# A change to a kernel

A Trainium2 kernel in Tile for eight cores. Each change is traced through the code before it is run; then its result is given, and at the end why.

## The inputs

From the reference program:

~~~python
kernel_name = 'mk_recurrent_d1_jaxref_r8_307a46'
~~~

The reference program's inputs, by name, type and shape, before any split over the cores:

~~~text
L0_attn_x: bfloat16 [2, 2048, 128]
L0_attn_cpe1_w: bfloat16 [128, 1, 3]
L0_attn_cpe1_b: bfloat16 [128]
L0_attn_norm1_g: bfloat16 [128]
L0_attn_norm1_b: bfloat16 [128]
L0_attn_in_w: bfloat16 [128, 128]
L0_attn_in_b: bfloat16 [128]
L0_attn_actp_w: bfloat16 [128, 128]
L0_attn_actp_b: bfloat16 [128]
L0_attn_dwc_w: bfloat16 [128, 1, 3]
L0_attn_dwc_b: bfloat16 [128]
L0_attn_qk_w: bfloat16 [128, 256]
L0_attn_qk_b: bfloat16 [256]
L0_attn_lepe_w: bfloat16 [128, 1, 3]
L0_attn_lepe_b: bfloat16 [128]
L0_attn_out_w: bfloat16 [128, 128]
L0_attn_out_b: bfloat16 [128]
L0_attn_cpe2_w: bfloat16 [128, 1, 3]
L0_attn_cpe2_b: bfloat16 [128]
L0_attn_norm2_g: bfloat16 [128]
L0_attn_norm2_b: bfloat16 [128]
L0_attn_fc1_w: bfloat16 [128, 512]
L0_attn_fc1_b: bfloat16 [512]
L0_attn_fc2_w: bfloat16 [512, 128]
L0_attn_fc2_b: bfloat16 [128]
L0_ffn_Wg: bfloat16 [8, 128]
L0_ffn_W1: bfloat16 [8, 256, 128]
L0_ffn_W2: bfloat16 [8, 256, 128]
L0_ffn_W3: bfloat16 [8, 128, 256]
~~~

## The kernel

This version passes the check below.

~~~python
import contextlib
import numpy as np
import ml_dtypes
import concourse.bass as bass
import concourse.tile as tile
from concourse import mybir
from concourse.libnrt import PhysicalAddress, get_dma_mask_from_physical, logical_to_physical_core_id
BF = mybir.dt.bfloat16
F32 = mybir.dt.float32
ACTF = mybir.ActivationFunctionType
OP = mybir.AluOpType
NB = ml_dtypes.bfloat16
C_ID, C_CEN, C_J = 0, 128, 256
KC = 258
C_HM, C_HM2, C_F9, C_E9, C_P0 = 0, 128, 272, 400, 528
KD = 784
def input_shard_spec():
    return {}
def _const_tables():
    t = np.zeros((128, KC), np.float32)
    u = np.zeros((128, KD), np.float32)
    p = np.arange(128)
    t[:, C_ID:C_ID + 128] = np.eye(128)
    t[:, C_CEN:C_CEN + 128] = np.eye(128) - 1.0 / 128
    t[:, C_J] = 1.0 / 128
    same = (p[:, None] // 8) == (p[None, :] // 8)
    u[:, C_HM:C_HM + 128] = same
    u[:, C_HM2:C_HM2 + 128] = same / 2048.0
    u[:, C_HM2 + 128:C_HM2 + 144] = (p[:, None] // 8 == np.arange(16)[None, :]) / 2048.0
    u[p, C_F9 + p % 8] = 1.0
    u[:, C_E9 + 8] = 1.0
    u[0, C_P0:C_P0 + 128] = 1.0
    u[1, C_P0 + 128:C_P0 + 256] = 1.0
    return t.astype(NB), u.astype(NB)
def _ptabs():
    t = np.zeros((8, 72, 144), np.float32)
    w = np.zeros((8, 3, 520), np.float32)
    for me in range(8):
        for r in range(8):
            if r // 4 != me // 4:
                continue
            for i in range(8):
                t[me, r * 9 + i, i:128:8] = 1.0
            t[me, r * 9 + 8, 128:144] = 1.0
        w[me, 0, :] = 1.0
        w[me, 1, 4] = 1.0 if me % 4 == 0 else 0.0
        w[me, 2, 515] = 1.0 if me % 4 == 3 else 0.0
    return t.astype(NB), w.astype(NB)
def _edge():
    t = np.zeros((8, 128, 5), np.float32)
    for me in range(8):
        l, r = me % 4 == 0, me % 4 == 3
        t[me, :, 0] = 0.0 if l else 1.0
        t[me, :, 1] = 0.0 if r else 1.0
        t[me, :, 2:5] = 1e-5
        if l:
            t[me, 0:4, 2] = 1e35
            t[me, 0:3, 3] = 1e35
        if r:
            t[me, 4:8, 2] = 1e35
            t[me, 125:128, 4] = 1e35
    return t
def kernel(tc, ins, outs):
    nc = tc.nc
    A = lambda k: ins["L0_attn_" + k]
    x_in = A("x")[:, :, :].rearrange("b n c -> (b n) c")
    od = outs[0][:, :, :].rearrange("b n c -> (b n) c")
    c1, c2 = _const_tables()
    t72, tind = _ptabs()
    ctab = nc.inline_tensor(c1, name="ctab")
    dtab = nc.inline_tensor(c2, name="dtab")
    ptab = nc.inline_tensor(t72, name="ptab")
    itab = nc.inline_tensor(tind, name="itab")
    btab = nc.inline_tensor(_edge(), name="btab")
    wscr = nc.dram_tensor("wscr", [8, 512], BF)
    with contextlib.ExitStack() as ctx:
        sb = ctx.enter_context(tc.sbuf_pool(name="sb", bufs=1))
        wk = ctx.enter_context(tc.sbuf_pool(name="wk", bufs=10))
        psb = ctx.enter_context(tc.psum_pool(name="psb", bufs=2))
        pex = ctx.enter_context(tc.psum_pool(name="pex", bufs=2))
        pey = ctx.enter_context(tc.psum_pool(name="pey", bufs=2))
        pacc = ctx.enter_context(tc.psum_pool(name="pacc", bufs=1))
        T = lambda name, shape, dt=BF: sb.tile(shape, dt, name=name)
        V, S, P, G, Y = nc.vector, nc.scalar, nc.tensor, nc.gpsimd, nc.sync
        def ring(pool, tag):
            def alloc(dt=F32):
                n = 512 if dt == F32 else 1024
                return pool.tile([128, n], dt, name="ps_" + tag, tag=tag)
            return alloc
        PB, P1, P2 = ring(psb, "b"), ring(pex, "e"), ring(pey, "f")
        turn = [0]
        def PX(dt=F32):
            turn[0] += 1
            return (P1, P2)[turn[0] % 2](dt)
        wall = T("wall", [128, 8, 768])
        all72 = T("all72", [72, 128])
        every = T("every", [128, 7, 2, 256])
        ctx.enter_context(tc.manual_schedule())
        cc = ctx.enter_context(tc.collective(replica_groups=[list(range(8))], shared_outs=[wall[:], all72[:], every[:]], sems=4))
        xa = T("xa", [128, 2, 2, 128])
        xh = T("xh", [128, 128])
        edge = T("edge", [128, 5], F32)
        pt72 = T("pt72", [72, 144])
        ind = T("ind", [128, 520])
        con = T("con", [128, KC])
        con2 = T("con2", [128, KD])
        wdB = T("wdB", [128, 128, 3])
        inw = T("inw", [128, 128])
        actw = T("actw", [128, 128])
        qkw = T("qkw", [128, 256])
        wg = T("wg", [128, 128])
        w1o = T("w1o", [128, 2, 128])
        w2o = T("w2o", [128, 2, 128])
        w3o = T("w3o", [128, 256])
        outw = T("outw", [128, 128])
        f1w = T("f1w", [128, 512])
        f2w = T("f2w", [128, 4, 128])
        fc1c = T("fc1c", [128, 4])
        f1bc = T("f1bc", [128, 4], F32)
        qk2 = T("qk2", [128, 256])
        fin2 = T("fin2", [128, 2, 128])
        finb = T("finb", [128, 2, 128], F32)
        ones = T("ones", [128, 264])
        hl = T("hl", [128, 128])
        wtok = T("wtok", [128, 4, 128])
        names = [("cpe1_w", 3), ("cpe1_b", 1), ("dwc_w", 3), ("dwc_b", 1), ("norm1_g", 1), ("norm1_b", 1), ("in_b", 1),
                 ("lepe_w", 3), ("cpe2_w", 3), ("actp_b", 1), ("lepe_b", 1), ("out_b", 1), ("cpe2_b", 1), ("norm2_g", 1), ("norm2_b", 1)]
        at, o = {}, 0
        for n, w in names:
            at[n] = (o, w)
            o += w
        prm = T("prm", [128, o])
        prf = T("prf", [128, o], F32)
        col16 = lambda n: prm[:, at[n][0]:at[n][0] + 1]
        col = lambda n: prf[:, at[n][0]:at[n][0] + 1]
        tap = lambda n, k: prf[:, at[n][0] + k:at[n][0] + k + 1]
        def lp(eng, n):
            o, w = at[n]
            src = A(n)[:, :, :].rearrange("c o k -> c (o k)") if w == 3 else A(n)[:].rearrange("(c o) -> c o", o=1)
            eng.dma_start(out=prm[:, o:o + w], in_=src)
        zz = T("zz", [128, 128])
        epsb = T("epsb", [128, 1], F32)
        warm = T("warm", [128, 1], F32)
        V.memset(zz[:], 0.0)
        V.memset(wg[:], 0.0)
        V.memset(epsb[:], 1e-5)
        V.memset(xh[:], 0.0)
        pid = Y.partition_id()
        Y.dma_start(out=xa[:], in_=x_in[bass.ds(pid * 512, 512), :].rearrange("(c p j) d -> p c j d", c=2, j=2))
        S.dma_start(out=con[:], in_=ctab[:, :])
        lp(S, "cpe1_w")
        S.dma_start(out=wg[0:8, :], in_=ins["L0_ffn_Wg"][:, :])
        S.activation(out=warm[:], in_=epsb[:], func=ACTF.Sqrt)
        Y.dma_start(out=xh[0:4, :], in_=x_in[bass.ds((pid * 512 + 4092) % 4096, 4), :])
        Y.dma_start(out=xh[4:8, :], in_=x_in[bass.ds((pid * 512 + 512) % 4096, 4), :])
        for n in ("cpe1_b", "norm1_g", "dwc_w", "dwc_b", "norm1_b", "in_b", "out_b", "lepe_w", "cpe2_w", "cpe2_b", "norm2_g"):
            lp(G, n)
        V.memset(ind[:], 0.0)
        V.memset(qk2[:], 0.0)
        V.memset(qk2[0:2, :], 1.0)
        Y.dma_start(out=w1o[:], in_=ins["L0_ffn_W1"][bass.ds(pid, 1), :, :].rearrange("o (p j) d -> p (o j) d", j=2))
        Y.dma_start(out=edge[:], in_=btab[bass.ds(pid, 1), :, :].rearrange("o p k -> (o p) k"))
        Y.dma_start(out=w2o[:], in_=ins["L0_ffn_W2"][bass.ds(pid, 1), :, :].rearrange("o (p j) d -> p (o j) d", j=2))
        Y.dma_start(out=w3o[:], in_=ins["L0_ffn_W3"][bass.ds(pid, 1), :, :].rearrange("o d h -> (o d) h"))
        Y.dma_start(out=wdB[:].rearrange("p c k -> p (c k)"), in_=A("dwc_w")[:, :, :].rearrange("c o k -> (o) (c k)").broadcast_to([128, 384]))
        Y.dma_start(out=inw[:], in_=A("in_w")[:, :])
        Y.dma_start(out=ind[0:3, :], in_=itab[bass.ds(pid, 1), :, :].rearrange("o p k -> (o p) k"))
        Y.dma_start(out=qkw[:], in_=A("qk_w")[:, :])
        Y.dma_start(out=qk2[0:1, :], in_=A("qk_b")[None, :])
        Y.dma_start(out=con2[:], in_=dtab[:, :])
        Y.dma_start(out=actw[:], in_=A("actp_w")[:, :])
        Y.dma_start(out=pt72[:], in_=ptab[bass.ds(pid, 1), :, :].rearrange("o p k -> (o p) k"))
        lp(Y, "actp_b")
        lp(Y, "lepe_b")
        ident = con[:, C_ID:C_ID + 128]
        cen = con[:, C_CEN:C_CEN + 128]
        half = T("half", [128, 8], F32)
        m1 = T("m1", [128, 1], F32)
        mv = T("mv", [128, 5, 2], F32)
        V.memset(half[:], -0.5)
        V.memset(m1[:], -1.0)
        V.memset(mv[:, 4, :], 1.0)
        V.memset(ones[:], 1.0)
        V.memset(hl[:], 0.0)
        V.memset(wtok[:], 0.0)
        pfs = [pacc.tile([128, 512], F32, name=f"pf{c}") for c in range(2)]
        pfc = [p[:, 0:256] for p in pfs]
        def keep(k):
            for _ in range(k):
                P.matmul(pfc[0][:, 0:128], lhsT=zz[:], rhs=zz[:], start=True, stop=True, skip_group_check=True)
        def diag(D, base, n):
            for k in range(3):
                G.tensor_scalar(out=D[k][:], in0=base, scalar1=tap(n, k), scalar2=1.0, op0=OP.mult, op1=OP.mult)
        D1c, D1, DL, D2c, D2 = ([T(f"{n}{k}", [128, 128]) for k in range(3)] for n in ("D1c", "D1", "DL", "D2c", "D2"))
        keep(30)
        oB = at["lepe_w"][0]
        cx = at["cpe2_w"][0] + 1
        V.tensor_copy(out=prf[:, 0:3:2], in_=prm[:, 0:3:2])
        V.tensor_scalar(out=prf[:, 1:2], in0=prm[:, 1:2], scalar1=1.0, scalar2=None, op0=OP.add)
        for k in range(3):
            V.tensor_scalar(out=D1c[k][:], in0=cen, scalar1=tap("cpe1_w", k), scalar2=None, op0=OP.mult)
            S.activation(out=D1[k][:], in_=ident, func=ACTF.Identity, scale=tap("cpe1_w", k))
        st = T("st", [128, 5, 6], F32)
        for cj in range(4):
            V.bn_stats(out=st[:, cj, :], in_=xa[:, cj // 2, cj % 2, :])
        pxr = PX(BF)
        for cj in range(4):
            P.transpose(pxr[:, cj * 128:(cj + 1) * 128], xa[:, cj // 2, cj % 2, :], ident)
        xr = T("xr", [128, 520])
        S.copy(out=xr[:, 0:256], in_=pxr[:, 0:256])
        pgt = PB(BF)
        P.transpose(pgt[:, 0:128], wg[:], ident)
        P.transpose(pgt[:, 128:256], xh[:], ident)
        S.copy(out=xr[:, 256:512], in_=pxr[:, 256:512])
        wgT = T("wgT", [128, 8])
        S.copy(out=wgT[:], in_=pgt[:, 0:8])
        S.copy(out=xr[:, 512:520], in_=pgt[:, 128:136])
        keep(3)
        pca, pcb = PB(), PB()
        P.matmul(pca[:, 0:256], lhsT=cen, rhs=xr[:, 0:256], start=True, stop=True)
        P.matmul(pcb[:, 0:264], lhsT=cen, rhs=xr[:, 256:520], start=True, stop=True)
        pb = PX()
        P.matmul(pb[:, 8:16], lhsT=cen, rhs=wgT[:], start=True, stop=True)
        P.matmul(pb[:, 0:1], lhsT=cen, rhs=col16("cpe1_b"), start=True, stop=True)
        for cj in range(4):
            V.bn_aggr(out=mv[:, cj, :], in_=st[:, cj, :])
        V.bn_stats(out=st[0:8, 4, :], in_=xh[0:8, :])
        sd = T("sd", [128, 5], F32)
        S.activation(out=sd[:, 0:4], in_=mv[:, 0:4, 1], func=ACTF.Sqrt, bias=epsb[:])
        V.bn_aggr(out=mv[0:8, 4, :], in_=st[0:8, 4, :])
        rsb = T("rsb", [128, 5])
        rs0 = T("rs0", [128, 4], F32)
        xc = T("xc", [128, 520])
        S.copy(out=xc[:, 0:256], in_=pca[:, 0:256])
        with nc.allow_low_precision("scale"):
            V.reciprocal(out=rsb[:, 0:4], in_=sd[:, 0:4])
        S.activation(out=sd[:, 4:5], in_=mv[:, 4:5, 1], func=ACTF.Sqrt, bias=edge[:, 2:3])
        S.copy(out=xc[:, 256:520], in_=pcb[:, 0:264])
        bb = T("bb", [128, 16], F32)
        wgc = T("wgc", [128, 16])
        V.tensor_copy(out=wgc[:, 0:8], in_=pb[:, 8:16])
        V.tensor_copy(out=bb[:, 0:1], in_=pb[:, 0:1])
        V.reciprocal(out=rs0[:], in_=sd[:, 0:4])
        V.tensor_tensor(out=wgc[:, 8:16], in0=pb[:, 8:16], in1=wgc[:, 0:8], op=OP.subtract)
        hf = T("hf", [128, 5], F32)
        V.tensor_scalar(out=hf[:], in0=prm[:, 4:9], scalar1=0.5, scalar2=None, op0=OP.mult)
        keep(4)
        psa, psc = PB(), pfs[1]
        for j in range(2):
            P.matmul(psa[:, 128 * j:128 * j + 128], lhsT=rsb[:, j:j + 1].broadcast_to([128, 128]), rhs=ident, start=True, stop=True)
        for j in range(2):
            P.matmul(psc[:, 128 * j:128 * j + 128], lhsT=rsb[:, 2 + j:3 + j].broadcast_to([128, 128]), rhs=ident, start=True, stop=True)
        with nc.allow_low_precision("scale"):
            V.reciprocal(out=rsb[:, 4:5], in_=sd[:, 4:5])
        P.matmul(psc[:, 256:264], lhsT=rsb[:, 4:5].broadcast_to([128, 128]), rhs=ident[:, 0:8], start=True, stop=True)
        pg = PX()
        for cj in range(4):
            P.matmul(pg[:, cj * 16:cj * 16 + 16], lhsT=xr[:, cj * 128:cj * 128 + 128], rhs=wgc[:], start=True, stop=True)
        xn = T("xn", [128, 520])
        xnv = [xn[:, 4 + 256 * c:260 + 256 * c].rearrange("q (p j) -> q j p", j=2) for c in range(2)]
        v3 = lambda a: a.rearrange("q (j p) -> q j p", j=2)
        V.tensor_tensor(out=xnv[0], in0=v3(xc[:, 0:256]), in1=v3(psa[:, 0:256]), op=OP.mult)
        c1x, c1r = v3(xc[:, 256:512]), v3(psc[:, 0:256])
        V.tensor_tensor(out=xnv[1][:, :, 0:4], in0=c1x[:, :, 0:4], in1=c1r[:, :, 0:4], op=OP.mult)
        for o, c in ((0, 0), (4, 516)):
            V.tensor_tensor(out=xn[:, c:c + 4], in0=xc[:, 512 + o:516 + o], in1=psc[:, 256 + o:260 + o], op=OP.mult)
        V.tensor_tensor(out=xnv[1][:, :, 4:128], in0=c1x[:, :, 4:128], in1=c1r[:, :, 4:128], op=OP.mult)
        lg2 = T("lg2", [128, 4, 16], F32)
        wsum = T("wsum", [128, 1], F32)
        V.tensor_copy(out=lg2[:].rearrange("p a b -> p (a b)"), in_=pg[:, 0:64])
        V.reduce_sum(out=wsum[:], in_=hf[:, 0:3], axis=mybir.AxisListType.X)
        inwk = [T(f"inwk{k}", [128, 128]) for k in range(3)]
        wmine = T("wmine", [128, 768])
        pw12 = PX(BF)
        for j in range(2):
            P.transpose(pw12[:, j * 128:(j + 1) * 128], w1o[:, j, :], ident)
        for j in range(2):
            P.transpose(pw12[:, 256 + j * 128:384 + j * 128], w2o[:, j, :], ident)
        S.copy(out=wmine[:, 0:512], in_=pw12[:, 0:512])
        ch1 = [(1, 262), (263, 256)]
        ycs = T("ycs", [128, 520])
        sq = T("sq", [128, 520])
        py1 = []
        def conv1(ci):
            c0, n = ch1[ci]
            py = PB()
            py1.append(py)
            for k in range(3):
                P.matmul(py[:, 0:n], lhsT=D1c[k][:], rhs=xn[:, c0 - 1 + k:c0 - 1 + k + n], start=(k == 0), stop=(k == 2))
            S.activation(out=sq[:, c0:c0 + n], in_=py[:, 0:n], func=ACTF.Square, bias=bb[:, 0:1])
        conv1(0)
        pbi = PX()
        P.matmul(pbi[:, 0:1], lhsT=inw[:], rhs=col16("norm1_b"), start=True, stop=True)
        V.tensor_tensor(out=bb[:, 1:2], in0=pbi[:, 0:1], in1=col16("in_b"), op=OP.add)
        pw3 = PX(BF)
        w3v = w3o[:].rearrange("d (p j) -> d j p", j=2)
        for j in range(2):
            P.transpose(pw3[:, j * 128:(j + 1) * 128], w3v[:, j, :], ident)
        V.tensor_copy(out=wmine[:, 512:768], in_=pw3[:, 0:256])
        V.tensor_tensor(out=inwk[0][:], in0=inw[:], in1=wdB[:, :, 0], op=OP.mult)
        cc.remote_dma_broadcast_einops(wall[:], wmine[:], remote_sem=cc.sems[0], repeat="R p f -> S p R f")
        cc.wait_inc(cc.sems[0], 16, acquire=[wall[:]])
        conv1(1)
        lg = T("lg", [128, 4, 8], F32)
        srt = T("srt", [128, 4, 8], F32)
        s12 = T("s12", [128, 4], F32)
        dl = T("dl", [128, 4, 8], F32)
        msk = T("msk", [128, 4, 8], F32)
        th = T("th", [128, 4, 8], F32)
        G.tensor_scalar(out=hl[:, 0:1], in0=bb[:, 1:2], scalar1=wsum[:], scalar2=hf[:, 3:4], op0=OP.mult, op1=OP.add)
        G.tensor_scalar(out=hl[:, 1:3], in0=hf[:, 0:3:2], scalar1=bb[:, 1:2], scalar2=-1.0, op0=OP.mult, op1=OP.mult)
        for k in range(1, 3):
            G.tensor_tensor(out=inwk[k][:], in0=inw[:], in1=wdB[:, :, k], op=OP.mult)
        G.tensor_tensor(out=lg[:], in0=lg2[:, :, 0:8], in1=lg2[:, :, 8:16], op=OP.add)
        G.tensor_tensor(out=lg[:], in0=lg[:], in1=rs0[:].unsqueeze(2).broadcast_to([128, 4, 8]), op=OP.mult)
        G.tensor_copy(out=prf[:, oB:oB + 6], in_=prm[:, oB:oB + 6])
        G.tensor_copy(out=prf[:, 3:11], in_=prm[:, 3:11])
        diag(DL, ident, "lepe_w")
        G.tensor_scalar(out=prf[:, cx:cx + 1], in0=prf[:, cx:cx + 1], scalar1=1.0, scalar2=1.0, op0=OP.add, op1=OP.mult)
        xn1 = T("xn1", [128, 520])
        xi = T("xi", [128, 520])
        act = T("act", [128, 520])
        def var_cols(sqt, pc):
            pv = PX()
            for i, (c, a, b) in enumerate(pc):
                P.matmul(pv[:, i:i + 1], lhsT=sqt[:, c:c + 128], rhs=con[:, C_J:C_J + 1], start=True, stop=True)
            return pv
        def spread(rr, pc, alloc):
            pB = alloc()
            o = 0
            for i, (c, a, b) in enumerate(pc):
                P.matmul(pB[:, o:o + b - a], lhsT=rr[:, i:i + 1].broadcast_to([128, 128]), rhs=ident[:, a:b], start=True, stop=True)
                o += b - a
            return pB, o
        pcs = [[(1, 0, 128), (126, 3, 128), (135, 119, 128)], [(263, 0, 125), (388, 0, 3), (391, 0, 128)]]
        sds = [T(f"sd1{ci}", [128, 3], F32) for ci in range(2)]
        rrs = [T(f"rr1{ci}", [128, 3]) for ci in range(2)]
        def ln1_sd(ci):
            pv = var_cols(sq, pcs[ci])
            S.activation(out=sds[ci][:], in_=pv[:, 0:3], func=ACTF.Sqrt, bias=edge[:, 3 + ci:4 + ci])
        def ln1_y(ci):
            c0, n = ch1[ci]
            V.tensor_scalar(out=ycs[:, c0:c0 + n], in0=py1[ci][:, 0:n], scalar1=bb[:, 0:1], scalar2=hf[:, 4:5], op0=OP.add, op1=OP.mult)
        def ln1_rr(ci):
            with nc.allow_low_precision("scale"):
                V.reciprocal(out=rrs[ci][:], in_=sds[ci][:])
        pBs = []
        def ln1_mul(ci):
            c0, n = ch1[ci]
            V.tensor_tensor(out=xn1[:, c0:c0 + n], in0=ycs[:, c0:c0 + n], in1=pBs[ci][:, 0:n], op=OP.mult)
        ch3 = [(3, 258), (261, 256)]
        lep = T("lep", [128, 520])
        sho = T("sho", [128, 520])
        def conv(D, src, ci, p):
            c0, n = ch3[ci]
            for k in range(3):
                P.matmul(p[:, 0:n], lhsT=D[k][:], rhs=src[:, c0 - 1 + k:c0 - 1 + k + n], start=(k == 0), stop=(k == 2))
        def conv_out(p, dst, ci, bias):
            c0, n = ch3[ci]
            S.activation(out=dst[:, c0:c0 + n], in_=p[:, 0:n], func=ACTF.Identity, bias=bias)
        conv(D1, xn, 0, pfs[1])
        ln1_sd(0)
        ln1_y(0)
        keep(2)
        ln1_sd(1)
        ln1_rr(0)
        S.activation(out=warm[:], in_=epsb[:], func=ACTF.Tanh)
        keep(2)
        pBs.append(spread(rrs[0], pcs[0], PX)[0])
        pr6 = PX(BF)
        P.transpose(pr6[:, 0:128], hl[:], ident)
        psh = PB()
        conv(D1, xn, 1, psh)
        ln1_y(1)
        ln1_rr(1)
        xib = T("xib", [128, 128])
        V.tensor_copy(out=xib[:], in_=pr6[:, 0:128])
        ln1_mul(0)
        pBs.append(spread(rrs[1], pcs[1], PX)[0])
        xiv = xi[:, 4:516].rearrange("q (c p j) -> q c j p", c=2, j=2)
        kt = T("kt", [128, 4, 128])
        vt = T("vt", [128, 4, 128])
        chx = [(2, 260), (262, 256)]
        pxs = []
        thx = []
        def xi_mm(ci):
            c0, n = chx[ci]
            px = PX()
            P.matmul(px[:, 0:n], lhsT=xib[:], rhs=ind[:, c0:c0 + n], start=True, stop=False)
            for k in range(3):
                P.matmul(px[:, 0:n], lhsT=inwk[k][:], rhs=xn1[:, c0 - 1 + k:c0 - 1 + k + n], start=False, stop=(k == 2))
            pxs.append(px)
            t = wk.tile([128, 264], BF, name="thx")
            thx.append(t)
            S.activation(out=t[:, 0:n], in_=px[:, 0:n], func=ACTF.Tanh)
        def xi_mul(ci):
            c0, n = chx[ci]
            V.scalar_tensor_tensor(out=xi[:, c0:c0 + n], in0=thx[ci][:, 0:n], scalar=1.0, in1=pxs[ci][:, 0:n], op0=OP.add, op1=OP.mult)
            c = 2 if ci == 0 else 516
            G.tensor_scalar(out=xi[:, c:c + 2], in0=xi[:, c:c + 2], scalar1=edge[:, ci:ci + 1], scalar2=1.0, op0=OP.mult, op1=OP.mult)
        V.tensor_tensor(out=bb[:, 11:12], in0=col16("cpe1_b"), in1=col16("out_b"), op=OP.add)
        conv_out(psh, sho, 1, bb[:, 11:12])
        xi_mm(0)
        ln1_mul(1)
        for cj in range(4):
            V.max(out=srt[:, cj, :], in_=lg[:, cj, :])
        xi_mul(0)
        xi_mm(1)
        V.tensor_tensor(out=s12[:], in0=srt[:, :, 0], in1=srt[:, :, 1], op=OP.add)
        V.tensor_tensor(out=msk[:], in0=lg[:], in1=srt[:, :, 1:2].broadcast_to([128, 4, 8]), op=OP.is_ge)
        xi_mul(1)
        V.scalar_tensor_tensor(out=dl[:], in0=s12[:].unsqueeze(2).broadcast_to([128, 4, 8]), scalar=-0.5, in1=lg[:], op0=OP.mult, op1=OP.add)
        conv_out(pfs[1], sho, 0, bb[:, 11:12])
        diag(D2c, cen, "cpe2_w")
        diag(D2, ident, "cpe2_w")
        G.tensor_copy(out=prf[:, oB + 6:oB + 11], in_=prm[:, oB + 6:oB + 11])
        for c in (3, 516):
            G.tensor_scalar(out=sho[:, c:c + 1], in0=sho[:, c:c + 1], scalar1=edge[:, c // 516:c // 516 + 1], scalar2=1.0, op0=OP.mult, op1=OP.mult)
        pks = []
        ek = T("ek", [128, 512])
        ktf = kt[:].rearrange("p a b -> p (a b)")
        vtf = vt[:].rearrange("p a b -> p (a b)")
        def k_mm(c):
            pk = PX()
            for j in range(2):
                o = j * 128
                P.matmul(pk[:, o:o + 128], lhsT=xiv[:, c, j, :], rhs=qkw[:, 128:256], start=True, stop=False)
                P.matmul(pk[:, o:o + 128], lhsT=ones[:, 0:128], rhs=qk2[:, 128:256], start=False, stop=True)
            pks.append(pk)
            S.activation(out=ek[:, 256 * c:256 * c + 256], in_=pk[:, 0:256], func=ACTF.Exp, bias=m1[:])
        def k_out(c):
            V.scalar_tensor_tensor(out=ktf[:, 256 * c:256 * c + 256], in0=ek[:, 256 * c:256 * c + 256], scalar=1.0, in1=pks[c][:, 0:256], op0=OP.min, op1=OP.max)
        pvt = PB(BF)
        pw = PX(BF)
        wT = T("wT", [128, 512])
        wB = T("wB", [128, 8, 512])
        def v_tr(c):
            for j in range(2):
                P.transpose(pvt[:, (2 * c + j) * 128:(2 * c + j + 1) * 128], xiv[:, c, j, :], ident)
        k_mm(0)
        S.activation(out=th[:], in_=dl[:], func=ACTF.Tanh)
        k_mm(1)
        k_out(0)
        V.scalar_tensor_tensor(out=wtok[:, :, 0:8], in0=th[:], scalar=1.0, in1=msk[:], op0=OP.add, op1=OP.mult)
        for c in range(2):
            v_tr(c)
        k_out(1)
        V.tensor_copy(out=vtf[:], in_=pvt[:, 0:512])
        xo = xn[:, 4:516]
        xws = [T(f"xw{e}", [128, 512]) for e in range(8)]
        def xw_p(e):
            p = P2()
            P.matmul(p[:], lhsT=con2[:, C_P0 + 128 * e:C_P0 + 128 * e + 128], rhs=wT[:], start=True, stop=True)
            V.tensor_tensor(out=xws[e][:], in0=xo, in1=p[:], op=OP.mult)
        q = T("q", [128, 520])
        def q_mm(ci, pq):
            c0, n = ch3[ci]
            P.matmul(pq[:, 0:n], lhsT=qkw[:, 0:128], rhs=xi[:, c0:c0 + n], start=True, stop=False)
            P.matmul(pq[:, 0:n], lhsT=qk2[:, 0:128], rhs=ones[:, 0:n], start=False, stop=True)
            eq = wk.tile([128, 264], BF, name="eq")
            S.activation(out=eq[:, 0:n], in_=pq[:, 0:n], func=ACTF.Exp, bias=m1[:])
            return lambda: V.scalar_tensor_tensor(out=q[:, c0:c0 + n], in0=eq[:, 0:n], scalar=1.0, in1=pq[:, 0:n], op0=OP.min, op1=OP.max)
        ggs = {}
        s1s = {}
        def p1(i):
            e, j = i // 2, i % 2
            p = P1()
            P.matmul(p[:], lhsT=wall[:, e, j * 128:(j + 1) * 128], rhs=xo, start=True, stop=True)
            s1s[i] = wk.tile([128, 512], BF, name="s1")
            S.activation(out=s1s[i][:], in_=p[:], func=ACTF.Silu)
        q0 = q_mm(0, PB())
        q1 = q_mm(1, pfs[1])
        for cj in range(4):
            P.transpose(pw[:, cj * 128:(cj + 1) * 128], wtok[:, cj, :], ident)
        S.mul(out=wT[:].rearrange("e (c p j) -> e c j p", c=2, j=2), in_=pw[:, 0:512].rearrange("e (c j p) -> e c j p", c=2, j=2), mul=0.25)
        for e in range(1, 8):
            Y.dma_start(out=wB[:, e, :], in_=wT[e:e + 1, :].unsqueeze(1).broadcast_to([1, 128, 512]))
        lp(Y, "norm2_b")
        Y.dma_start(out=outw[:], in_=A("out_w")[:, :])
        Y.dma_start(out=f1w[:], in_=A("fc1_w")[:, :])
        Y.dma_start(out=fc1c[:], in_=A("fc1_b")[:].rearrange("(k p) -> p k", p=128))
        Y.dma_start(out=f2w[:], in_=A("fc2_w")[:, :].rearrange("(k p) d -> p k d", p=128))
        Y.dma_start(out=fin2[:, 0, :], in_=A("cpe2_b")[None, :].broadcast_to([128, 128]))
        Y.dma_start(out=fin2[:, 1, :], in_=A("fc2_b")[None, :].broadcast_to([128, 128]))
        q0()
        q1()
        pkv = P1()
        pc9 = pfs[0][:, 256:384]
        for cj in range(4):
            P.matmul(pkv[:, 0:128], lhsT=vt[:, cj, :], rhs=kt[:, cj, :], start=(cj == 0), stop=(cj == 3))
        for cj in range(4):
            P.matmul(pc9, lhsT=con2[:, C_E9:C_E9 + 128], rhs=kt[:, cj, :], start=(cj == 0), stop=False, skip_group_check=True)
        kvm = T("kvm", [128, 128])
        V.tensor_tensor(out=kvm[:], in0=pkv[:, 0:128], in1=con2[:, C_HM:C_HM + 128], op=OP.mult)
        p1(0)
        P.matmul(pc9, lhsT=con2[:, C_F9:C_F9 + 128], rhs=kvm[:], start=False, stop=True, skip_group_check=True)
        xw_p(0)
        mine9 = T("mine9", [9, 128])
        V.tensor_copy(out=mine9[:], in_=pfs[0][0:9, 256:384])
        cc.remote_dma_broadcast_einops(all72[:], mine9[:], remote_sem=cc.sems[1], repeat="R p f -> S (R p) f")
        cc.wait_inc(cc.sems[1], 16, acquire=[all72[:]])
        p1(1)
        pls = [PB(), PB()]
        conv(DL, xi, 0, pls[0])
        conv_out(pls[0], lep, 0, col("lepe_b"))
        def xw(e, eng):
            eng.tensor_tensor(out=xws[e][:], in0=xo, in1=wB[:, e, :], op=OP.mult)
        def p2(i, cs=(0, 1)):
            e, j = i // 2, i % 2
            a, b = 256 * cs[0], 256 * cs[-1] + 256
            p = P2()
            P.matmul(p[:, 0:b - a], lhsT=wall[:, e, 256 + j * 128:384 + j * 128], rhs=xws[e][:, a:b], start=True, stop=True)
            if i not in ggs:
                ggs[i] = wk.tile([128, 512], BF, name="gg")
            return lambda: V.tensor_tensor(out=ggs[i][:, a:b], in0=s1s[i][:, a:b], in1=p[:, 0:b - a], op=OP.mult)
        def pf_mm(i, cs=(0, 1)):
            e, j = i // 2, i % 2
            gv = ggs[i][:].rearrange("q (c p j) -> q c j p", c=2, j=2)
            for c, t in [(c, t) for c in cs for t in range(2)]:
                P.matmul(pfc[c][:, t * 128:t * 128 + 128], lhsT=gv[:, c, t, :], rhs=wall[:, e, 512 + j * 128:640 + j * 128],
                         start=(i == 0 and t == 0), stop=(i == 15), skip_group_check=True)
        ahead = [3]
        def step(i, more=1):
            p2(i)()
            if i > 1:
                pf_mm(i - 2)
            for _ in range(more):
                if ahead[0] < 16:
                    p1(ahead[0])
                    ahead[0] += 1
        kvb = T("kvb", [128, 144])
        a3 = T("a3", [128, 520])
        x2 = T("x2", [128, 520])
        qz = T("qz", [128, 520])
        xcs = T("xcs", [128, 512])
        sq2 = T("sq2", [128, 512])
        xn2 = T("xn2", [128, 512])
        hT = T("hT", [128, 2, 2, 2, 256])
        pcd = [[(3, 0), (131, 0), (133, 126)], [(261, 0), (389, 0)]]
        def act_mm(ci):
            c0, n = ch3[ci]
            pa = PB()
            P.matmul(pa[:, 0:n], lhsT=actw[:], rhs=xn1[:, c0:c0 + n], start=True, stop=True)
            S.activation(out=act[:, c0:c0 + n], in_=pa[:, 0:n], func=ACTF.Silu, bias=bb[:, 2:3], scale=2.0)
        rze = T("rze", [128, 5, 128])
        dn = T("dn", [128, 80], F32)
        rz = T("rz", [128, 80])
        def den_mm():
            pd = PB()
            for i, (c, a) in enumerate(pcd[0] + pcd[1]):
                P.matmul(pd[:, 16 * i:16 * i + 16], lhsT=q[:, c:c + 128], rhs=kvb[:, 128:144], start=True, stop=True)
            V.tensor_scalar(out=dn[:], in0=pd[:, 0:80], scalar1=1e-6, scalar2=None, op0=OP.add)
            with nc.allow_low_precision("scale"):
                V.reciprocal(out=rz[:], in_=dn[:])
        def den_out():
            S.copy(out=rze[:].rearrange("p m (h d) -> p (m h) d", d=8), in_=rz[:].unsqueeze(2).broadcast_to([128, 80, 8]))
        def scale_q(ci):
            c0, n = ch3[ci]
            pz = PB()
            o = 0
            for i, (c, a) in enumerate(pcd[ci]):
                P.matmul(pz[:, o:o + 128 - a], lhsT=rze[:, 3 * ci + i, :], rhs=ident[:, a:128], start=True, stop=True)
                o += 128 - a
            V.tensor_tensor(out=qz[:, c0:c0 + n], in0=q[:, c0:c0 + n], in1=pz[:, 0:n], op=OP.mult)
        def lepe_attn(ci):
            c0, n = ch3[ci]
            pl = PB()
            P.matmul(pl[:, 0:n], lhsT=ident, rhs=lep[:, c0:c0 + n], start=True, stop=False)
            P.matmul(pl[:, 0:n], lhsT=kvb[:, 0:128], rhs=qz[:, c0:c0 + n], start=False, stop=True)
            V.tensor_tensor(out=a3[:, c0:c0 + n], in0=act[:, c0:c0 + n], in1=pl[:, 0:n], op=OP.mult)
        def out_proj(ci):
            c0, n = ch3[ci]
            p = PB()
            P.matmul(p[:, 0:n], lhsT=outw[:], rhs=a3[:, c0:c0 + n], start=True, stop=True)
            V.tensor_tensor(out=x2[:, c0:c0 + n], in0=sho[:, c0:c0 + n], in1=p[:, 0:n], op=OP.add)
        def conv2():
            pys = [PB(), PB()]
            for c in range(2):
                for k in range(3):
                    P.matmul(pys[c][:, 0:256], lhsT=D2c[k][:], rhs=x2[:, 3 + 256 * c + k:3 + 256 * c + k + 256], start=(k == 0), stop=(k == 2))
            for func, dst in ((ACTF.Square, sq2), (ACTF.Identity, xcs)):
                for c in range(2):
                    S.activation(out=dst[:, 256 * c:256 * c + 256], in_=pys[c][:, 0:256], func=func, bias=bb[:, 3:4])
        rr2 = {}
        pc2 = [[(256 * c, 0, 128), (256 * c + 128, 0, 128)] for c in range(2)]
        def ln2a():
            pv = PB()
            for i in range(4):
                P.matmul(pv[:, i:i + 1], lhsT=sq2[:, 128 * i:128 * i + 128], rhs=con[:, C_J:C_J + 1], start=True, stop=True)
            vv = T("vv", [128, 4], F32)
            V.tensor_scalar(out=vv[:], in0=pv[:, 0:4], scalar1=1e-5, scalar2=None, op0=OP.add)
            for c in range(2):
                rr2[c] = T(f"rr2{c}", [128, 2])
                G.tensor_tensor(out=rr2[c][:], in0=vv[:, 2 * c:2 * c + 2], in1=half[:, 0:2], op=OP.pow)
        def ln2b(c):
            pB, o = spread(rr2[c], pc2[c], PB)
            V.tensor_tensor(out=xn2[:, 256 * c:256 * c + 256], in0=xcs[:, 256 * c:256 * c + 256], in1=pB[:, 0:256], op=OP.mult)
        f1g = T("f1g", [128, 512])
        phs = {}
        psos = []
        def f1bias():
            p = PB()
            for k in range(4):
                P.matmul(p[:, k:k + 1], lhsT=f1w[:, k * 128:(k + 1) * 128], rhs=col16("norm2_b"), start=True, stop=True)
            V.tensor_tensor(out=f1bc[:], in0=p[:, 0:4], in1=fc1c[:], op=OP.add)
        def fc1(c, h, alloc):
            ph = alloc()
            phs[c, h] = ph
            for i in range(2):
                k = 2 * h + i
                P.matmul(ph[:, 256 * i:256 * i + 256], lhsT=f1g[:, k * 128:(k + 1) * 128], rhs=xn2[:, 256 * c:256 * c + 256], start=True, stop=True)
        def gelu(c, h):
            for i in range(2):
                k = 2 * h + i
                S.activation(out=hT[:, c, h, i, :], in_=phs[c, h][:, 256 * i:256 * i + 256], func=ACTF.Gelu, bias=f1bc[:, k:k + 1])
        tg = T("tg", [128, 512])
        so = T("so", [128, 512])
        ob = T("ob", [128, 512])
        def s_pre(c, alloc):
            psos.append(alloc())
            pso = psos[c]
            for j in range(2):
                o = pso[:, j * 128:(j + 1) * 128]
                for k in range(3):
                    b0 = 3 + 256 * c + k
                    P.matmul(o, lhsT=x2[:, b0:b0 + 256].rearrange("q (p j) -> q j p", j=2)[:, j, :], rhs=D2[k][:], start=(j == 0 and k == 0), stop=False, skip_group_check=True)
        def s_post(c):
            pso = psos[c]
            for k in range(4):
                for j in range(2):
                    P.matmul(pso[:, j * 128:(j + 1) * 128], lhsT=hT[:, c, k // 2, k % 2, :].rearrange("q (p j) -> q j p", j=2)[:, j, :], rhs=f2w[:, k, :],
                             start=False, stop=(k == 3), skip_group_check=True)
        def s_out(c):
            V.tensor_tensor(out=so[:, 256 * c:256 * c + 256], in0=finb[:].rearrange("p j d -> p (j d)"), in1=psos[c][:, 0:256], op=OP.add)
        def send(c):
            (Y, S)[c].dma_start(out=od[256 * c:256 * c + 256, :].rearrange("(p j) d -> p j d", j=2),
                        in_=ob[:, 256 * c:256 * c + 256].rearrange("p (j d) -> p j d", j=2))
            for arm in tc.SwitchCoreId([mybir.EngineType.Pool, mybir.EngineType.SP], n=128):
                r = arm.logical % 8
                base = arm.logical - r
                phys = [logical_to_physical_core_id(base + i, arm.node_id_4) for i in range(8)]
                if r:
                    to = PhysicalAddress.from_phys(phys[0], node_id=arm.node_id_4)
                    cc.remote_dma(every[:, r - 1, c, :], ob[:, 256 * c:256 * c + 256], remote_sem=cc.sems[2 + c],
                                  pid=to.pnc, routing_id=to.rid,
                                  dma_engine_mask=get_dma_mask_from_physical(phys[r], phys[0]))
                else:
                    inc = sum(bin(get_dma_mask_from_physical(phys[i], phys[0])).count("1") for i in range(1, 8))
                    cc.wait_inc(cc.sems[2 + c], inc, acquire=[every[:, :, c, :]])
                    Y.dma_start(out=od[512:4096, :].rearrange("(r c p j) d -> c p r (j d)", c=2, j=2, r=7)[c], in_=every[:, :, c, :])
        def fin(c):
            h = slice(256 * c, 256 * c + 256)
            tmp = wk.tile([128, 256], BF, name="tmp")
            us = wk.tile([128, 256], BF, name="us")
            S.activation(out=tg[:, h], in_=pfc[c], func=(ACTF.Tanh, ACTF.Silu)[c], scale=(1.0, 2.0)[c])
            last = lambda: V.tensor_tensor(out=ob[:, h], in0=tmp[:], in1=xa[:, c, :, :].rearrange("p j d -> p (j d)"), op=OP.add)
            if c == 0:
                return (lambda: V.tensor_tensor(out=us[:], in0=so[:, h], in1=pfc[c], op=OP.mult),
                        lambda: V.scalar_tensor_tensor(out=tmp[:], in0=tg[:, h], scalar=1.0, in1=us[:], op0=OP.add, op1=OP.mult), last)
            return (lambda: V.tensor_tensor(out=tmp[:], in0=tg[:, h], in1=so[:, h], op=OP.mult), last)
        xw(1, G)
        xw(2, G)
        xw(3, G)
        pb2 = pfs[0][:, 384:386]
        P.matmul(pb2[:, 0:1], lhsT=actw[:], rhs=col16("norm1_b"), start=True, stop=True)
        P.matmul(pb2[:, 1:2], lhsT=cen, rhs=col16("cpe2_b"), start=True, stop=True)
        p2(0)()
        p2(1)()
        p1(2)
        conv(DL, xi, 1, pls[1])
        conv_out(pls[1], lep, 1, col("lepe_b"))
        S.activation(out=bb[:, 2:3], in_=pb2[:, 0:1], func=ACTF.Identity, bias=col("actp_b"))
        S.copy(out=bb[:, 3:4], in_=pb2[:, 1:2])
        p1(3)
        pe = PB()
        P.matmul(pe[:, 0:144], lhsT=all72[:], rhs=pt72[:], start=True, stop=True)
        V.tensor_tensor(out=kvb[:], in0=pe[:, 0:144], in1=con2[:, C_HM2:C_HM2 + 144], op=OP.mult)
        p1(4)
        ahead[0] = 5
        den_mm()
        act_mm(0)
        den_out()
        step(2)
        step(3)
        g4 = p2(4)
        scale_q(0)
        scale_q(1)
        g4()
        pf_mm(2)
        act_mm(1)
        p1(7)
        p1(8)
        ahead[0] = 9
        for c in (3, 516):
            G.tensor_scalar(out=act[:, c:c + 1], in0=act[:, c:c + 1], scalar1=edge[:, c // 516:c // 516 + 1], scalar2=1.0, op0=OP.mult, op1=OP.mult)
        for e in range(4, 8):
            xw(e, G)
        for j in range(2):
            G.tensor_tensor(out=finb[:, j, :], in0=fin2[:, 0, :], in1=fin2[:, 1, :], op=OP.add)
        lepe_attn(0)
        lepe_attn(1)
        step(5, 2)
        out_proj(0)
        out_proj(1)
        step(6)
        f1bias()
        conv2()
        G.tensor_scalar(out=f1g[:], in0=f1w[:], scalar1=col("norm2_g"), scalar2=1.0, op0=OP.mult, op1=OP.mult)
        step(7, 0)
        step(8)
        ln2a()
        step(9, 2)
        step(10)
        ln2b(0)
        ln2b(1)
        step(11)
        fc1(0, 0, PB)
        fc1(0, 1, PB)
        gelu(0, 0)
        gelu(0, 1)
        step(12)
        s_pre(0, P1)
        fc1(1, 0, P1)
        p2(13, (0,))()
        p2(14, (0,))()
        pf_mm(11)
        pf_mm(12)
        fc1(1, 1, PB)
        gelu(1, 0)
        gelu(1, 1)
        p2(15, (0,))()
        s_pre(1, PB)
        p2(13, (1,))()
        s_post(0)
        s_out(0)
        pf_mm(13, (0,))
        pf_mm(14, (0,))
        pf_mm(15, (0,))
        p2(14, (1,))()
        f0 = fin(0)
        f0[0]()
        f0[1]()
        s_post(1)
        p2(15, (1,))()
        f0[2]()
        send(0)
        pf_mm(13, (1,))
        s_out(1)
        pf_mm(14, (1,))
        pf_mm(15, (1,))
        for f in fin(1):
            f()
        send(1)
~~~

## The check

Each version is built for the chip and then run in the instruction-level simulator with its race detector on. The run must end, and the outputs must be finite and agree with the reference within bounds. A version can fail by a data race, a semaphore race, a deadlock, NaN or inf, wrong values, a read of memory that it has not written, or a refusal by the build. The simulator fills memory that was never written with NaN and refuses most reads of bytes that still belong to an earlier tile. Tile gives a tile its slot at its first write; tiles of one tag take their slots in the order in which the code first writes them, while other ready work may be reordered; a deadlock over slots is found when the kernel is built.

## Change 1, to the kernel above

~~~diff
--- before.py
+++ after.py
@@ -47,18 +47,18 @@
         w[me, 2, 515] = 1.0 if me % 4 == 3 else 0.0
     return t.astype(NB), w.astype(NB)
 def _edge():
-    t = np.zeros((8, 128, 5), np.float32)
+    t = np.zeros((8, 128, 13), np.float32)
     for me in range(8):
         l, r = me % 4 == 0, me % 4 == 3
         t[me, :, 0] = 0.0 if l else 1.0
         t[me, :, 1] = 0.0 if r else 1.0
-        t[me, :, 2:5] = 1e-5
+        t[me, :, 3:5] = 1e-5
         if l:
-            t[me, 0:4, 2] = 1e35
             t[me, 0:3, 3] = 1e35
         if r:
-            t[me, 4:8, 2] = 1e35
             t[me, 125:128, 4] = 1e35
+        for i in range(8):
+            t[me, i, 5 + i] = 0.0 if (l if i < 4 else r) else 1.0
     return t
 def kernel(tc, ins, outs):
     nc = tc.nc
@@ -99,7 +99,7 @@
         cc = ctx.enter_context(tc.collective(replica_groups=[list(range(8))], shared_outs=[wall[:], all72[:], every[:]], sems=4))
         xa = T("xa", [128, 2, 2, 128])
         xh = T("xh", [128, 128])
-        edge = T("edge", [128, 5], F32)
+        edge = T("edge", [128, 13], F32)
         pt72 = T("pt72", [72, 144])
         ind = T("ind", [128, 520])
         con = T("con", [128, KC])
@@ -148,18 +148,19 @@
         pid = Y.partition_id()
         Y.dma_start(out=xa[:], in_=x_in[bass.ds(pid * 512, 512), :].rearrange("(c p j) d -> p c j d", c=2, j=2))
         S.dma_start(out=con[:], in_=ctab[:, :])
+        spid = S.partition_id()
+        S.dma_start(out=xh[0:4, :], in_=x_in[bass.ds((spid * 512 + 4092) % 4096, 4), :])
         lp(S, "cpe1_w")
         S.dma_start(out=wg[0:8, :], in_=ins["L0_ffn_Wg"][:, :])
         S.activation(out=warm[:], in_=epsb[:], func=ACTF.Sqrt)
-        Y.dma_start(out=xh[0:4, :], in_=x_in[bass.ds((pid * 512 + 4092) % 4096, 4), :])
         Y.dma_start(out=xh[4:8, :], in_=x_in[bass.ds((pid * 512 + 512) % 4096, 4), :])
+        Y.dma_start(out=edge[:], in_=btab[bass.ds(pid, 1), :, :].rearrange("o p k -> (o p) k"))
         for n in ("cpe1_b", "norm1_g", "dwc_w", "dwc_b", "norm1_b", "in_b", "out_b", "lepe_w", "cpe2_w", "cpe2_b", "norm2_g"):
             lp(G, n)
         V.memset(ind[:], 0.0)
         V.memset(qk2[:], 0.0)
         V.memset(qk2[0:2, :], 1.0)
         Y.dma_start(out=w1o[:], in_=ins["L0_ffn_W1"][bass.ds(pid, 1), :, :].rearrange("o (p j) d -> p (o j) d", j=2))
-        Y.dma_start(out=edge[:], in_=btab[bass.ds(pid, 1), :, :].rearrange("o p k -> (o p) k"))
         Y.dma_start(out=w2o[:], in_=ins["L0_ffn_W2"][bass.ds(pid, 1), :, :].rearrange("o (p j) d -> p (o j) d", j=2))
         Y.dma_start(out=w3o[:], in_=ins["L0_ffn_W3"][bass.ds(pid, 1), :, :].rearrange("o d h -> (o d) h"))
         Y.dma_start(out=wdB[:].rearrange("p c k -> p (c k)"), in_=A("dwc_w")[:, :, :].rearrange("c o k -> (o) (c k)").broadcast_to([128, 384]))
@@ -201,73 +202,75 @@
             V.tensor_scalar(out=D1c[k][:], in0=cen, scalar1=tap("cpe1_w", k), scalar2=None, op0=OP.mult)
             S.activation(out=D1[k][:], in_=ident, func=ACTF.Identity, scale=tap("cpe1_w", k))
         st = T("st", [128, 5, 6], F32)
-        for cj in range(4):
-            V.bn_stats(out=st[:, cj, :], in_=xa[:, cj // 2, cj % 2, :])
-        pxr = PX(BF)
-        for cj in range(4):
-            P.transpose(pxr[:, cj * 128:(cj + 1) * 128], xa[:, cj // 2, cj % 2, :], ident)
+        sd = T("sd", [128, 5], F32)
+        rsb = T("rsb", [128, 5])
+        rs0 = T("rs0", [128, 4], F32)
+        stats = lambda cj: V.bn_stats(out=st[:, cj, :], in_=xa[:, cj // 2, cj % 2, :])
+        aggr = lambda cj: V.bn_aggr(out=mv[:, cj, :], in_=st[:, cj, :])
+        stats(0)
+        stats(1)
+        stats(2)
+        aggr(0)
+        aggr(1)
+        stats(3)
+        V.bn_stats(out=st[0:8, 4, :], in_=xh[0:8, :])
+        aggr(2)
+        aggr(3)
+        V.bn_aggr(out=mv[0:8, 4, :], in_=st[0:8, 4, :])
         xr = T("xr", [128, 520])
-        S.copy(out=xr[:, 0:256], in_=pxr[:, 0:256])
+        for c in range(2):
+            pxr = PX(BF)
+            for j in range(2):
+                P.transpose(pxr[:, j * 128:(j + 1) * 128], xa[:, c, j, :], ident)
+            S.copy(out=xr[:, 256 * c:256 * c + 256], in_=pxr[:, 0:256])
         pgt = PB(BF)
         P.transpose(pgt[:, 0:128], wg[:], ident)
         P.transpose(pgt[:, 128:256], xh[:], ident)
-        S.copy(out=xr[:, 256:512], in_=pxr[:, 256:512])
+        S.activation(out=sd[:, 0:2], in_=mv[:, 0:2, 1], func=ACTF.Sqrt, bias=epsb[:])
         wgT = T("wgT", [128, 8])
+        S.copy(out=xr[:, 512:520], in_=pgt[:, 128:136])
         S.copy(out=wgT[:], in_=pgt[:, 0:8])
-        S.copy(out=xr[:, 512:520], in_=pgt[:, 128:136])
-        keep(3)
+        keep(2)
         pca, pcb = PB(), PB()
         P.matmul(pca[:, 0:256], lhsT=cen, rhs=xr[:, 0:256], start=True, stop=True)
+        xc = T("xc", [128, 520])
+        S.copy(out=xc[:, 0:256], in_=pca[:, 0:256])
+        S.activation(out=sd[:, 2:5], in_=mv[:, 2:5, 1], func=ACTF.Sqrt, bias=epsb[:])
         P.matmul(pcb[:, 0:264], lhsT=cen, rhs=xr[:, 256:520], start=True, stop=True)
+        S.copy(out=xc[:, 256:520], in_=pcb[:, 0:264])
         pb = PX()
         P.matmul(pb[:, 8:16], lhsT=cen, rhs=wgT[:], start=True, stop=True)
         P.matmul(pb[:, 0:1], lhsT=cen, rhs=col16("cpe1_b"), start=True, stop=True)
-        for cj in range(4):
-            V.bn_aggr(out=mv[:, cj, :], in_=st[:, cj, :])
-        V.bn_stats(out=st[0:8, 4, :], in_=xh[0:8, :])
-        sd = T("sd", [128, 5], F32)
-        S.activation(out=sd[:, 0:4], in_=mv[:, 0:4, 1], func=ACTF.Sqrt, bias=epsb[:])
-        V.bn_aggr(out=mv[0:8, 4, :], in_=st[0:8, 4, :])
-        rsb = T("rsb", [128, 5])
-        rs0 = T("rs0", [128, 4], F32)
-        xc = T("xc", [128, 520])
-        S.copy(out=xc[:, 0:256], in_=pca[:, 0:256])
+        idh = T("idh", [128, 8])
         with nc.allow_low_precision("scale"):
-            V.reciprocal(out=rsb[:, 0:4], in_=sd[:, 0:4])
-        S.activation(out=sd[:, 4:5], in_=mv[:, 4:5, 1], func=ACTF.Sqrt, bias=edge[:, 2:3])
-        S.copy(out=xc[:, 256:520], in_=pcb[:, 0:264])
-        bb = T("bb", [128, 16], F32)
-        wgc = T("wgc", [128, 16])
-        V.tensor_copy(out=wgc[:, 0:8], in_=pb[:, 8:16])
-        V.tensor_copy(out=bb[:, 0:1], in_=pb[:, 0:1])
-        V.reciprocal(out=rs0[:], in_=sd[:, 0:4])
-        V.tensor_tensor(out=wgc[:, 8:16], in0=pb[:, 8:16], in1=wgc[:, 0:8], op=OP.subtract)
-        hf = T("hf", [128, 5], F32)
-        V.tensor_scalar(out=hf[:], in0=prm[:, 4:9], scalar1=0.5, scalar2=None, op0=OP.mult)
-        keep(4)
-        psa, psc = PB(), pfs[1]
+            V.reciprocal(out=rsb[:, 0:2], in_=sd[:, 0:2])
+            V.tensor_copy(out=idh[:], in_=edge[:, 5:13])
+            V.reciprocal(out=rsb[:, 2:5], in_=sd[:, 2:5])
+        keep(3)
+        psa, psc = pfs[1], PB()
         for j in range(2):
             P.matmul(psa[:, 128 * j:128 * j + 128], lhsT=rsb[:, j:j + 1].broadcast_to([128, 128]), rhs=ident, start=True, stop=True)
+        P.matmul(psc[:, 256:264], lhsT=rsb[:, 4:5].broadcast_to([128, 128]), rhs=idh[:], start=True, stop=True)
         for j in range(2):
             P.matmul(psc[:, 128 * j:128 * j + 128], lhsT=rsb[:, 2 + j:3 + j].broadcast_to([128, 128]), rhs=ident, start=True, stop=True)
-        with nc.allow_low_precision("scale"):
-            V.reciprocal(out=rsb[:, 4:5], in_=sd[:, 4:5])
-        P.matmul(psc[:, 256:264], lhsT=rsb[:, 4:5].broadcast_to([128, 128]), rhs=ident[:, 0:8], start=True, stop=True)
-        pg = PX()
-        for cj in range(4):
-            P.matmul(pg[:, cj * 16:cj * 16 + 16], lhsT=xr[:, cj * 128:cj * 128 + 128], rhs=wgc[:], start=True, stop=True)
-        xn = T("xn", [128, 520])
+        xn = T("xn", [128, 1032])
         xnv = [xn[:, 4 + 256 * c:260 + 256 * c].rearrange("q (p j) -> q j p", j=2) for c in range(2)]
         v3 = lambda a: a.rearrange("q (j p) -> q j p", j=2)
         V.tensor_tensor(out=xnv[0], in0=v3(xc[:, 0:256]), in1=v3(psa[:, 0:256]), op=OP.mult)
         c1x, c1r = v3(xc[:, 256:512]), v3(psc[:, 0:256])
+        h4 = lambda a: a.rearrange("q (h k) -> q h k", h=2)
+        V.tensor_tensor(out=xn[:].rearrange("q (h k) -> q h k", h=2)[:, :, 0:4], in0=h4(xc[:, 512:520]), in1=h4(psc[:, 256:264]), op=OP.mult)
         V.tensor_tensor(out=xnv[1][:, :, 0:4], in0=c1x[:, :, 0:4], in1=c1r[:, :, 0:4], op=OP.mult)
-        for o, c in ((0, 0), (4, 516)):
-            V.tensor_tensor(out=xn[:, c:c + 4], in0=xc[:, 512 + o:516 + o], in1=psc[:, 256 + o:260 + o], op=OP.mult)
         V.tensor_tensor(out=xnv[1][:, :, 4:128], in0=c1x[:, :, 4:128], in1=c1r[:, :, 4:128], op=OP.mult)
-        lg2 = T("lg2", [128, 4, 16], F32)
+        bb = T("bb", [128, 16], F32)
+        wgc = T("wgc", [128, 16])
+        V.tensor_copy(out=bb[:, 0:1], in_=pb[:, 0:1])
+        V.tensor_copy(out=wgc[:, 0:8], in_=pb[:, 8:16])
+        hf = T("hf", [128, 5], F32)
+        V.tensor_scalar(out=hf[:], in0=prm[:, 4:9], scalar1=0.5, scalar2=None, op0=OP.mult)
+        V.tensor_tensor(out=wgc[:, 8:16], in0=pb[:, 8:16], in1=wgc[:, 0:8], op=OP.subtract)
+        V.reciprocal(out=rs0[:], in_=sd[:, 0:4])
         wsum = T("wsum", [128, 1], F32)
-        V.tensor_copy(out=lg2[:].rearrange("p a b -> p (a b)"), in_=pg[:, 0:64])
         V.reduce_sum(out=wsum[:], in_=hf[:, 0:3], axis=mybir.AxisListType.X)
         inwk = [T(f"inwk{k}", [128, 128]) for k in range(3)]
         wmine = T("wmine", [128, 768])
@@ -301,6 +304,11 @@
         cc.remote_dma_broadcast_einops(wall[:], wmine[:], remote_sem=cc.sems[0], repeat="R p f -> S p R f")
         cc.wait_inc(cc.sems[0], 16, acquire=[wall[:]])
         conv1(1)
+        pg = PX()
+        for cj in range(4):
+            P.matmul(pg[:, cj * 16:cj * 16 + 16], lhsT=xr[:, cj * 128:cj * 128 + 128], rhs=wgc[:], start=True, stop=True)
+        lg2 = T("lg2", [128, 4, 16], F32)
+        V.tensor_copy(out=lg2[:].rearrange("p a b -> p (a b)"), in_=pg[:, 0:64])
         lg = T("lg", [128, 4, 8], F32)
         srt = T("srt", [128, 4, 8], F32)
         s12 = T("s12", [128, 4], F32)
@@ -451,7 +459,7 @@
         def xw_p(e):
             p = P2()
             P.matmul(p[:], lhsT=con2[:, C_P0 + 128 * e:C_P0 + 128 * e + 128], rhs=wT[:], start=True, stop=True)
-            V.tensor_tensor(out=xws[e][:], in0=xo, in1=p[:], op=OP.mult)
+            return lambda: V.tensor_tensor(out=xws[e][:], in0=xo, in1=p[:], op=OP.mult)
         q = T("q", [128, 520])
         def q_mm(ci, pq):
             c0, n = ch3[ci]
@@ -492,13 +500,14 @@
             P.matmul(pc9, lhsT=con2[:, C_E9:C_E9 + 128], rhs=kt[:, cj, :], start=(cj == 0), stop=False, skip_group_check=True)
         kvm = T("kvm", [128, 128])
         V.tensor_tensor(out=kvm[:], in0=pkv[:, 0:128], in1=con2[:, C_HM:C_HM + 128], op=OP.mult)
+        xw0 = xw_p(0)
+        P.matmul(pc9, lhsT=con2[:, C_F9:C_F9 + 128], rhs=kvm[:], start=False, stop=True, skip_group_check=True)
         p1(0)
-        P.matmul(pc9, lhsT=con2[:, C_F9:C_F9 + 128], rhs=kvm[:], start=False, stop=True, skip_group_check=True)
-        xw_p(0)
         mine9 = T("mine9", [9, 128])
         V.tensor_copy(out=mine9[:], in_=pfs[0][0:9, 256:384])
         cc.remote_dma_broadcast_einops(all72[:], mine9[:], remote_sem=cc.sems[1], repeat="R p f -> S (R p) f")
         cc.wait_inc(cc.sems[1], 16, acquire=[all72[:]])
+        xw0()
         p1(1)
         pls = [PB(), PB()]
         conv(DL, xi, 0, pls[0])
@@ -675,9 +684,9 @@
         pe = PB()
         P.matmul(pe[:, 0:144], lhsT=all72[:], rhs=pt72[:], start=True, stop=True)
         V.tensor_tensor(out=kvb[:], in0=pe[:, 0:144], in1=con2[:, C_HM2:C_HM2 + 144], op=OP.mult)
+        den_mm()
         p1(4)
         ahead[0] = 5
-        den_mm()
         act_mm(0)
         den_out()
         step(2)
~~~

### Trace

1. The hunks, in the diff's order.
 - `_edge`: 13 columns. Column 2 loses its 1e-5/1e35 entries and columns 5..12 become a masked 8x8 diagonal.
 - `edge`: [128, 13] fp32.
 - Loads: `xh[0:4]` moves from the Y queue to the S queue with `spid`. The `edge` DMA is issued earlier on Y.
 - LN0 block: the statistics are reordered. `pxr` becomes two PX tiles, `sd`/`rsb` are filled as 0:2 and 2:5, and `idh` is new. `psa` and `psc` swap between PB and `pfs[1]`. `xn` grows to 1032 columns, and one strided multiply writes both halos.
 - `pg`/`lg2` move behind `conv1(1)`.
 - `xw_p` returns a lambda, its matmul goes ahead of F9, and `p1(0)` goes after F9.
 - `den_mm()` goes ahead of `p1(4)`.

2. Edge table. Does anything still read column 2? The remaining reads are `edge[:, 3 + ci:4 + ci]`, `edge[:, ci:ci + 1]`, `edge[:, c // 516:...]` and `edge[:, 5:13]`; the old `bias=edge[:, 2:3]` is gone. `t[me, :, 3:5] = 1e-5` still fills both LN1 biases before the 1e35 overrides. The DMA moves [1,128,13] into [128,13], so the shapes agree.

3. Halo masking by value. The matmul gives out[m,n] = sum over k of rsb[k,4]·idh[k,n]. Row i of `idh` holds only column i, with `0.0 if (l if i < 4 else r) else 1.0`.
 - Core 0: columns 0..3 give 0 and columns 4..7 give rsb[4..7].
 - Core 3: columns 4..7 give 0. Core 5: all eight pass.
 - Could 0 times something non-finite arise? Rows 8..127 of `mv[:, 4, :]` are 1.0 by `V.memset(mv[:, 4, :], 1.0)`. Rows 0..7 come from real tokens, because the modulo wraps: core 0 loads tokens 4092..4095. With `bias=epsb` the square root is positive, so every rsb is finite.
 The former 1e35 gave about 3e-18, and now the value is exactly 0.

4. Strided halo write. With 1032 columns and h=2, k is 516, so `[:, :, 0:4]` is columns 0..3 and 516..519. `h4(xc[:, 512:520])` splits 512..515 and 516..519, and `psc` splits 256..259 and 260..263. Left and right land as the removed loop placed them. Are columns 520..1031, which nobody writes, ever read? `xo` ends at 516. `conv1(1)` with c0=263, n=256, k=2 reads 264..519. `conv(D1, xn, 1, ...)` with c0=261 ends at 517. The unwritten tail is never touched.

5. Loads. `S.dma_start(out=xh[0:4, :]...)` follows `V.memset(xh[:], 0.0)` in the code, so Tile makes it wait. The Y load writes rows 4..7, which are disjoint. `spid` belongs to the Scalar engine and is used only by the Scalar queue, and the Trainium skill names SP and ACT as the HWDGE issuers. The readers, `bn_stats` of `xh[0:8]` and the transpose of `xh`, come after both DMAs. `idh` has its write, `V.tensor_copy(out=idh[:], in_=edge[:, 5:13])`, before the matmul, and `edge` is loaded before that copy.

6. Statistics. `aggr(0)` and `aggr(1)` follow their `stats`, `stats(3)` precedes `aggr(3)`, and halo `bn_stats` precedes its `bn_aggr`. Scalar reads `mv[:, 0:2, 1]` and `mv[:, 2:5, 1]`, and the two writes cover all five `sd` columns. `rsb` 0:2 and 2:5 cover five; the bf16 reciprocals lie inside `allow_low_precision`. `rs0` still reads `sd[:, 0:4]` after both. Same-engine visibility on VectorE needs a semaphore by the Trainium skill's DRAIN warning (VectorE page); Tile generates these waits.

7. Queue cycle in this block?
 - Scalar: xr0, xr1, sqrt 0:2, xr halo, wgT, xc0, sqrt 2:5, xc1.
 - Tensor: two pairs of x transposes, wg and xh transposes, keep, pca, pcb, pb, keep, psa, psc.
 - Vector: statistics, reciprocals and `idh`, multiplies, then the `pb` reads.
 xc0 waits for pca, which waits only for xr0. sqrt 2:5 waits for Vector statistics that depend only on DMAs. xc1 waits for pcb, whose xr inputs are earlier on Scalar. psa waits for rsb, which waits for sd. The Vector reads of `pb` sit behind the multiplies, but pb's matmuls precede psa, so every edge points to an earlier line.

8. PB slots (2). First writes: pgt, pca, pcb, psc, py0, py1, psh. pcb needs pgt, whose two Scalar copies are earlier. psc needs pca, read by the xc0 copy. py0 needs pcb, read by xc1. py1 needs psc, whose Vector multiplies all precede `conv1(0)`. psh needs py0, whose last read is `ln1_y(0)`, printed before psh. No tile waits on a later reader.

9. PX parity. The calls were pxr, pb, pg, pw12, pbi, pw3, which is 6; now they are pxr, pxr, pb, pw12, pbi, pw3, pg, which is 7. Every later PX tile changes tag. Does that form a slot cycle?
 - P2 (odd) in first-write order: pxr0, pb, pbi, pg, var1, pr6, xi0, k1, pw, xw0, p2(0), p2(1). `pw` is created before k1 but first written after it.
 - Two back: pg needs pb (the wgc reads are earlier); var1 needs pbi (the bb add); pr6 needs pg (the lg2 copy); xi0 needs var1 (the sqrt); k1 needs pr6 (the xib copy); pw needs xi0 (tanh and `xi_mul(0)`); xw0 needs k1 (exp and `k_out(1)`); p2(0) needs pw (`S.mul`); p2(1) needs xw0 (`xw0()`).
 - P1 (even): pxr1, pw12, pw3, var0, spread0, spread1, xi1, k0, pkv, p1(0), p1(1). xi1 needs spread0 (`ln1_mul(0)`); k0 needs spread1 (`ln1_mul(1)`); pkv needs xi1 (`xi_mul(1)`); p1(0) needs k0 (`k_out(0)`); p1(1) needs pkv (the kvm multiply).
 Each release lies earlier in the code than the write that needs it.

10. PSUM accumulation. psc takes three single matmuls in one bank with start=True; the flag clears bits, not data, per the Trainium skill's PSUM page, and nothing accumulates there. psa in `pfs[1]` is read by Vector before `conv(D1, xn, 0, pfs[1])` writes it, a tracked dependency. In `pfs[0]`, the pc9 group runs from E9 to F9, with only xw0 in a P2 bank now between them, so its bits survive.

11. Moved `pg`. It reads `xr` and all 16 columns of `wgc`; the subtract fills 8..15 well before. `lg2` is copied before the Pool add reads it. The sender path, `wmine` to `cc.sems[0]`, does not depend on pg, and counts of 16 are unchanged.

12. `xw0`. `xw_p(0)` reads `wT`, which `S.mul` writes earlier. Its lambda runs after the `mine9` copy and before `p2(0)` reads `xws[0]`. The mine9 copy waits on F9, and F9 on kvm, earlier on Vector. Closed.

13. `den_mm` needs `kvb`, written just before. Its PB tile needs pls[1], drained by the second `conv_out`. p1(4) does not feed it. SBUF growth is about 1.1 KiB, against a total far from full.

14. The riskiest changes are the parity shift of the PX rings and the halo mask. The first closes on `ln1_mul(1)`, `xi_mul(1)` and `k_out(1)` preceding the tiles that need them. The second closes on `t[me, i, 5 + i]` with finite rsb. The residual doubt is the build of `S.partition_id()`, whose inner code is not printed. No fault was found, so a pass is forecast.

Verdict before the run: it passes the check (chance of passing: 88 in 100).

### Result

The version passed the check.

## Why change 1 passed

A near version read memory that it had not written, or went out of bounds:

~~~text
concourse.bass_interp.WorkerFailure: Worker process crashed during simulation: 1 (exit code 1), 2 (exit code 1), 3 (exit code 1), 4 (exit code 1), 8 (exit code 1)
Worker 1 raised RuntimeError: Attempt to read data for sbuf tensor lg2_366 (id: 77) accessed memory that's uninitialized
(The other workers' errors are in this exception's `raised`, and on stderr.)
~~~

From that version to this one:

~~~diff
--- before.py
+++ after.py
@@ -309,4 +309,5 @@
             P.matmul(pg[:, cj * 16:cj * 16 + 16], lhsT=xr[:, cj * 128:cj * 128 + 128], rhs=wgc[:], start=True, stop=True)
         lg2 = T("lg2", [128, 4, 16], F32)
+        V.tensor_copy(out=lg2[:].rearrange("p a b -> p (a b)"), in_=pg[:, 0:64])
         lg = T("lg", [128, 4, 8], F32)
         srt = T("srt", [128, 4, 8], F32)
@@ -369,5 +370,4 @@
         ln1_sd(0)
         ln1_y(0)
-        V.tensor_copy(out=lg2[:].rearrange("p a b -> p (a b)"), in_=pg[:, 0:64])
         keep(2)
         ln1_sd(1)
~~~

It holds because the moved router logits keep their order from producer to reader. The change takes `pg` and `lg2` out of the first normalisation and sets them down after `conv1(1)`. There `V.tensor_copy(out=lg2[:].rearrange("p a b -> p (a b)"), in_=pg[:, 0:64])` stands ahead of the first reader, `G.tensor_tensor(out=lg[:], in0=lg2[:, :, 0:8], in1=lg2[:, :, 8:16], op=OP.add)`. Tile takes dependencies from accesses in the order in which the code makes them, so the Pool add, on another engine, waits for the Vector copy.

The near version differs in that one line only: its copy stands after `ln1_y(0)`, below the Pool add. At the add no write of `lg2` had been recorded, so there was nothing to wait for, and the run stopped with "Attempt to read data for sbuf tensor lg2_366 (id: 77) accessed memory that's uninitialized". The message names the tensor, not the instruction; the printed code has that add as its first reader. The deciding rule is Tile's tracking of read-after-write through the history of accesses, and the message fits it.

The matmul inputs are also early enough: the subtract into `wgc[:, 8:16]` and the Scalar copies into `xr` both come before `conv1(0)`.

On a chip. No chip run of this version is shown, and a pass in the simulator leaves that open.

The trace in hindsight. The forecast was right. Step 11 decided the place the near version shows to be fragile: "`lg2` is copied before the Pool add reads it". Step 14 nevertheless ranked the PX parity shift and the halo mask as riskiest.

One step is loose. Step 13: "SBUF growth is about 1.1 KiB" holds: recounted per partition, `xn` grows by 512 × 2 = 1024 bytes, `edge` by 8 × 4 = 32 and `idh` adds 32 (16, padded to 32), which is 1088 bytes, or 1.06 KiB; but its "total far from full" was not added up.

Step 9's counts of 6 and 7 PX calls before the shared tail recount correctly. Step 14's doubt about `S.partition_id()` is settled by the pass for build and simulation.

To carry over. When a producer block is moved later in a Tile kernel, check that each tile's write still stands in the code ahead of its first reader on every engine, since a reader written earlier gets no wait for it.
